# A change to a kernel

A Trainium2 kernel in raw Bass. Each change is traced through the code before it is run; then its result is given, and at the end why.

## The inputs

From the reference program:

~~~python
kernel_name = 'mk_audio_tower_d4_tok_audfeat1024_r4_0fc6c4'
~~~

The reference program's inputs, by name, type and shape:

~~~text
x: float32 [32, 375, 80]
L0_tok_W1: float32 [640, 256]
L0_tok_b1: float32 [256]
L0_tok_W2: float32 [256, 256]
L0_tok_b2: float32 [256]
L0_tok_gamma: float32 [256]
L0_tok_beta: float32 [256]
L0_attn_ln_g: float32 [256]
L0_attn_ln_b: float32 [256]
L0_attn_w_qkv: float32 [768, 256]
L0_attn_b_qkv: float32 [768]
L0_attn_w_ent: float32 [1, 256]
L0_attn_b_ent: float32 [1]
L0_attn_w_out: float32 [256, 256]
L0_attn_b_out: float32 [256]
L0_ffn_weight_int8: int8 [256, 256]
L0_ffn_weight_scale: float32 [256, 1]
L0_ffn_bias: float32 [256]
L1_attn_Wqkv: float32 [256, 768]
L1_attn_bqkv: float32 [768]
L1_attn_Wproj: float32 [256, 256]
L1_attn_bproj: float32 [256]
L1_ffn_w_freq_real: float32 [256, 256]
L1_ffn_w_freq_imag: float32 [256, 256]
L1_ffn_bias: float32 [256]
L2_attn_w_attn: float32 [256, 768]
L2_attn_w_proj: float32 [256, 256]
L2_attn_lambda_q1: float32 [8]
L2_attn_lambda_q2: float32 [8]
L2_attn_lambda_k1: float32 [8]
L2_attn_lambda_k2: float32 [8]
L2_attn_gamma: float32 [16]
L2_ffn_Wr: float32 [256, 8]
L2_ffn_W1: float32 [8, 256, 1024]
L2_ffn_W2: float32 [8, 1024, 256]
L3_attn_W_in: float32 [256, 1024]
L3_attn_conv_w: float32 [512, 4]
L3_attn_conv_b: float32 [512]
L3_attn_W_x: float32 [512, 48]
L3_attn_W_dt: float32 [16, 512]
L3_attn_b_dt: float32 [512]
L3_attn_A_log: float32 [512, 16]
L3_attn_D: float32 [512]
L3_attn_W_out: float32 [512, 256]
L3_attn_gamma: float32 [256]
L3_attn_beta: float32 [256]
L3_ffn_gw1: float32 [64, 256]
L3_ffn_gb1: float32 [64]
L3_ffn_gw2: float32 [8, 64]
L3_ffn_gb2: float32 [8]
L3_ffn_qWm: float32 [256, 256]
L3_ffn_qU: float32 [8, 256, 16]
L3_ffn_qS: float32 [8, 16]
L3_ffn_qV: float32 [8, 16, 256]
L3_ffn_qb: float32 [256]
L3_ffn_kWm: float32 [256, 256]
L3_ffn_kU: float32 [8, 256, 16]
L3_ffn_kS: float32 [8, 16]
L3_ffn_kV: float32 [8, 16, 256]
L3_ffn_kb: float32 [256]
L3_ffn_vWm: float32 [256, 256]
L3_ffn_vU: float32 [8, 256, 16]
L3_ffn_vS: float32 [8, 16]
L3_ffn_vV: float32 [8, 16, 256]
L3_ffn_vb: float32 [256]
L3_ffn_oWm: float32 [256, 256]
L3_ffn_oU: float32 [8, 256, 16]
L3_ffn_oS: float32 [8, 16]
L3_ffn_oV: float32 [8, 16, 256]
L3_ffn_ob: float32 [256]
~~~

## The kernel

This version passes the check below. Parts that the changes do not touch are left out, as marked.

~~~python
import math
from contextlib import ExitStack
import numpy as np
import concourse.bass as bass
from concourse import mybir
F32 = mybir.dt.float32
BF16 = mybir.dt.bfloat16
I8 = mybir.dt.int8
I32 = mybir.dt.int32
U32 = mybir.dt.uint32
ACT = mybir.ActivationFunctionType
ALU = mybir.AluOpType
AX = mybir.AxisListType
P = 128
# ... lines 15 to 17 left out
T = 93
# ... lines 19 to 22 left out
GT = GU * T
HEADS, HD = 16, 16
MASKED = -1.0e30
ROUND = 1.5 * 2.0 ** 23
class Chain:
    def __init__(self, eng, sem, base=0):
        self.eng, self.sem, self.base = eng, sem, base
    def link(self, ins):
        self.base = self.base + 1
        ins.then_inc(self.sem, 1)
        self.eng.wait_ge(self.sem, self.base)
class Scope:
# ... lines 35 to 43 left out
    def sb(self, name, shape, dt=F32):
        return self.stack.enter_context(self.nc.sbuf_tensor(f"{self.name}_{name}", shape, dt))
    def ps(self, name, shape, dt=F32):
        return self.stack.enter_context(self.nc.psum_tensor(f"{self.name}_{name}", shape, dt))
    def sem(self, name):
        self.semaphores.append(self.nc.alloc_semaphore(f"{self.name}_{name}"))
        return self.semaphores[-1]
def constants(nc, top, shared):
    shared["ident"] = ident = top.sb("ident", [P, P])
    shared["ident16"] = ident16 = top.sb("ident16", [P, P], BF16)
# ... lines 54 to 56 left out
    shared["sent"] = nc.dram_tensor("moe_sent", (TILES * ROWS, D), F32, kind="Internal").ap()
    with Scope(nc, "const") as s:
        filled = s.sem("filled")
        with nc.Block() as block:
            @block.gpsimd
            def _(pool):
# ... lines 63 to 66 left out
                pool.affine_select(out=ident[:, :], in_=ident[:, :], compare_op=ALU.not_equal, fill=1.0, base=0,
                                   pattern=[[-1, P]], channel_multiplier=1).then_inc(filled, 1)
            @block.vector
            def _(dve):
                dve.wait_ge(filled, 4)
                dve.tensor_copy(ident16[:, :], ident[:, :]).then_inc(filled, 1)
                dve.wait_ge(filled, 5)
def tokenizer(nc, shared, dram):
# ... lines 75 to 77 left out
    rows = [P, P, BLOCK - 2 * P]
    with Scope(nc, "tok") as s:
# ... lines 80 to 106 left out
        with nc.Block() as block:
            @block.sync
            def _(sync):
                for half in range(2):
                    for c in range(3):
                        sync.dma_start(w1[0:rows[c], half, c, :],
                                       dram["tok_W1"][half, c * P:c * P + rows[c], :]).then_inc(w_loaded, 16)
# ... lines 114 to 117 left out
            def _(act):
                for part in range(4):
                    for c in range(3):
                        act.dma_start(frames[0:rows[c], c, 8 * part:8 * part + 8, :],
                                      dram["frames"][c * P:c * P + rows[c], 8 * part:8 * part + 8, :]
                                      ).then_inc(frames_loaded[part], 16)
# ... lines 124 to 140 left out
            def _(pe):
                pe.wait_ge(w_loaded, 7 * 16)
                def layers(g):
                    for m in range(DC):
                        pe.wait_ge(first_relu, 2 * g)
                        for n in range(6):
                            half, c = n // 3, n % 3
                            mm = pe.matmul(ps1[:, m, 0:GT], w1[0:rows[c], half, c, m * P:(m + 1) * P],
                                           frames[0:rows[c], c, bass.ds(g * GU, GU), half:half + T],
# ... lines 150 to 158 left out
                for part in range(4):
                    pe.wait_ge(frames_loaded[part], 48)
                    with pe.Fori(0, G // 4) as i:
                        layers(G // 4 * part + i)
# ... lines 163 to 214 left out
def norm_statistics_dve(dve, n, source, eps, first_only=False):
# ... lines 216 to 226 left out
    steps.base = 3
# ... lines 228 to 237 left out
def norm_root_pool(pool, n, minus_half):
    pool.wait_ge(n.spread, 1)
    for part in (slice(0, GU), slice(GU, B)):
        pool.tensor_tensor(n.rstd[0:T, part], n.tmp[0:T, 0, part], minus_half[0:T, part], ALU.pow).then_inc(n.rooted, 1)
# ... lines 242 to 266 left out
                       scale=1.0 if scale is None else scale[:, c:c + 1]).then_inc(n.xT_ready, 1)
class Attention:
    def __init__(self, s, maps, causal, exp_scale):
        self.maps, self.causal, self.exp_scale = maps, causal, exp_scale
        self.width = D // maps
        self.variants = P // 2 // self.width
        self.units = maps // 4
        self.banks_o = maps // HEADS
        self.q_all = s.sb("q_all", [P, DC, B * T])
        self.k_all = s.sb("k_all", [P, DC, B * T])
        self.v = s.sb("v", [P, B, HEADS, HD + 1])
# ... lines 278 to 297 stand in the diff
        self.ps_g = s.ps("general", [P, 2, 512])
        self.const_ready = s.sem("att_const")
        self.q_done = s.sem("q_done")
        self.k_done = s.sem("k_done")
        self.v_done = s.sem("v_done")
        self.q_ready = s.sem("q_ready")
        self.k_ready = s.sem("k_ready")
        self.v_ready = s.sem("v_ready")
        self.v_gated = None
        self.ranks_ready = None
# ... lines 308 to 313 stand in the diff
        self.scoredT = s.sem("scoredT")
        self.probs_ready = s.sem("probs_ready")
        self.weighed = s.sem("weighed")
        self.outputs_read = s.sem("outputs_read")
        self.ctx_ready = s.sem("ctx_ready")
        self.ctx_turned = s.sem("ctx_turned")
        self.ctxT_ready = s.sem("ctxT_ready")
        self.out_done = s.sem("out_done")
        self.added = s.sem("added")
        self.biased = s.sem("biased")
        self.half_split = s.sem("half_split")
        self.step = s.sem("att_step")
    def place(self, w):
        pair, half = w // 2, w % 2
        pairs = self.units // 2 // DC
        return pair // pairs, half, pair % pairs * 4
    def first_map(self, w):
        c, half, v = self.place(w)
        return (2 * c + half) * self.variants + v
def over_utterances(eng, body):
    body(0, 0, True, False)
    with eng.Fori(0, B // 2 - 1) as i:
        for j in range(2):
            body(2 * i + j + 1, 1 - j, False, False)
    body(B - 1, 1, False, True)
# ... lines 339 to 374 stand in the diff
    dve.sem_inc(a.outputs_read, 3 - a.banks_o)
def attention_constants_ready(a):
    return 10 if a.causal else 6
def attention_pool(pool, a, root=None):
    pool.wait_ge(a.step, 1)
    pool.wait_ge(a.q_ready, DC * G)
    pool.wait_ge(a.k_ready, DC * G)
    def cut(b, buf, c):
        pool.wait_ge(a.scoredT, a.units * b + (c + 1) * a.units // DC)
        pool.tensor_tensor(a.q[:, buf, c, :, :],
                           a.q_all[:, c, bass.ds(b * T, T)].unsqueeze(1).broadcast_to([P, a.variants, T]),
# ... lines 386 to 396 left out
    cut(2, 0, 0)
    with pool.Fori(0, B // 2 - 2) as i:
        for j in range(2):
            step(2 * i + j + 1, 1 - j)
    step(B - 3, 1)
    cut(B - 1, 1, 1)
    if root is not None:
        for b in (B - 3, B - 2, B - 1):
            root(b)
def attention_pe(pe, a, ident, ident16, w_out, before_out=None, extra_out=None):
# ... lines 407 to 449 stand in the diff
            pe.wait_ge(a.outputs_read, b + 1)
        pe.wait_ge(a.probs_ready, b * a.units + (w + 3))
        for j in range(4):
            m = a.first_map(w) + j
            if a.banks_o == 1:
                h, bank = m, buf
            else:
                h, bank = m // 2, m % 2
            mm = pe.matmul(a.ps_o[0:T, bank, h * (HD + 1):(h + 1) * (HD + 1)], a.probs[0:T, w % 4, j * T:(j + 1) * T],
                           a.v[0:T, b, h, :], start=True, stop=True, skip_group_check=True)
        mm.then_inc(a.weighed, 1)
    def turn_ctx(b, buf, first):
        pe.wait_ge(a.ctx_ready, b + 1)
        if not first:
# ... lines 464 to 466 left out
        for c in range(DC):
            mm = pe.transpose(a.ps_g[:, 1, c * T:(c + 1) * T], a.ctx[0:T, buf, c * P:(c + 1) * P], ident[0:T, 0:T])
        mm.then_inc(a.ctx_turned, 1)
    def project(b, first, last):
        pe.wait_ge(a.ctxT_ready, b + 1)
        if not first:
            pe.wait_ge(a.added, b)
        if not last:
            pe.wait_ge(a.maxT_ready, b + 2)
        if before_out is not None:
            before_out(b)
        for c in range(DC):
            mm = pe.matmul(a.ps_g[0:T, 0, 0:D], a.ctxT[:, c, :], w_out[:, c, :], start=(c == 0),
# ... lines 480 to 483 left out
    def utterance(b, buf, first, last, second=False):
        pairs = a.units // 2
        for p in range(pairs):
            if not last:
                scores(b + 1, 1 - buf, p)
            if p == pairs - 1 and not first:
# ... lines 490 to 494 left out
            if p == pairs - 1 and not first:
                project(b - 1, second, False)
        weigh(b, buf, a.units - 2)
        weigh(b, buf, a.units - 1)
# ... lines 499 to 501 left out
    for p in range(a.units // 2):
# ... lines 503 to 507 left out
def attention_act(act, a, ctx_scale=None, extra=None):
    def ctx_t(b):
        act.wait_ge(a.ctx_turned, b + 1)
        act.wait_ge(a.out_done, b)
        if ctx_scale is None:
            act.activation(a.ctxT[:, :, :], a.ps_g[:, 1, 0:DC * T], ACT.Copy).then_inc(a.ctxT_ready, 1)
        else:
            act.activation(a.ctxT[:, :, :], a.ps_g[:, 1, 0:DC * T], ACT.Copy,
                           scale=ctx_scale).then_inc(a.ctxT_ready, 1)
    def utterance(b, buf, first, last):
        for w in range(a.units):
            n = b * a.units + w
            act.wait_ge(a.scoredT, n + (2 * a.units + 1))
            act.wait_ge(a.weighed, n + 1)
            act.activation(a.probs[0:T, w % 4, :], a.ps_t[0:T, w % 2, 0:GT], ACT.Exp,
                           scale=a.exp_scale).then_inc(a.probs_ready, 1)
            if w == a.units - 3 and not first:
                ctx_t(b - 1)
                if extra is not None:
                    extra(b - 1)
    over_utterances(act, utterance)
    ctx_t(B - 1)
# ... lines 530 to 551 stand in the diff
            steps.begin(b)
        if p < len(contexts):
            contexts[p](b, buf)
        if p == len(contexts) - 1:
            steps.end()
        if p == len(contexts) and finish is not None:
            finish(b, buf)
# ... lines 559 to 566 stand in the diff
            split(b + 1)
        if not first:
            add(b - 1)
        if not last:
# ... lines 571 to 578 stand in the diff
    for p in range(a.units // 2):
        behind(B - 1, 1, p)
    add(B - 1)
    if shared is not None:
        measure_dve(dve, shared, B - 1, a.added, B)
class GroupSteps:
    def __init__(self, eng, sem, base, per):
        self.eng, self.sem, self.base, self.per = eng, sem, base, per
    def begin(self, g):
        self.g, self.n = g, 0
        return self
    def link(self, ins):
        self.n += 1
        ins.then_inc(self.sem, 1)
        self.eng.wait_ge(self.sem, self.g * self.per + (self.base + self.n))
    def end(self):
        assert self.n == self.per, (self.n, self.per)
def load_rows(eng, tile, vector, sem, rows=T):
    eng.dma_start(tile, vector.partition_broadcast(rows)).then_inc(sem, 16)
def project_group_pe(pe, a, n, g, last, w_qkv, v_cols, ident):
    pe.wait_ge(n.xT_ready, 2 * g + 2)
    for what, (bank, done, read) in enumerate(((a.ps_s, a.q_done, a.q_ready), (a.ps_t, a.k_done, a.k_ready))):
# ... lines 601 to 608 left out
    for u in range(GU):
        values_free_pe(pe, a, g, u)
        for c in range(DC):
            mm = pe.matmul(a.ps_g[0:T, u % 2, 0:v_cols], n.xT[:, c, u * T:(u + 1) * T],
# ... lines 613 to 619 left out
def queries_keys_act(act, a, g, q_bias, k_bias):
    for kept, bank, done, ready, bias in ((a.q_all, a.ps_s, a.q_done, a.q_ready, q_bias),
                                          (a.k_all, a.ps_t, a.k_done, a.k_ready, k_bias)):
# ... lines 623 to 626 left out
def gated_attention(nc, shared, dram):
    hidden, ident, ident16, minus_half = (shared[k] for k in ("hidden", "ident", "ident16", "minus_half"))
    TEMPERATURE, OUT_SCALE, EPS, EPS2 = 0.1, 0.1, 1e-5, 1e-6
    with Scope(nc, "gattn") as s:
        n = Norm(s, shared["stat"])
        a = Attention(s, HEADS, True, 1.0 / (math.sqrt(HD) * TEMPERATURE))
# ... lines 633 to 646 left out
        with nc.Block() as block:
# ... lines 648 to 684 left out
            def _(pe):
# ... lines 686 to 689 left out
                attention_pe(pe, a, ident, ident16, w_out)
            @block.vector
            def _(dve):
# ... lines 693 to 708 left out
                def group(g, last):
# ... lines 710 to 712 left out
                    for u in range(GU):
                        dve.wait_ge(a.v_done, GU * g + u + 1)
                        steps.link(dve.tensor_tensor(gate[0:T, 0, u:u + 1], a.ps_g[0:T, u % 2, D:D + 1], b_ent[0:T, :],
                                                     ALU.add))
                        dve.tensor_tensor(a.v[0:T, GU * g + u, :, 0:HD],
                                          a.ps_g[0:T, u % 2, 0:D].rearrange("p (h e) -> p h e", h=HEADS),
                                          v_bias[0:T, :].rearrange("p (h e) -> p h e", h=HEADS),
                                          ALU.add).then_inc(a.v_ready, 1)
                    dve.sem_inc(gate_in, 1)
# ... lines 722 to 732 left out
                def context(b, buf):
                    outputs = a.ps_o[0:T, buf, 0:HEADS * (HD + 1)].rearrange("p (h e) -> p h e", h=HEADS)
                    steps.link(dve.reciprocal(a.rden[0:T, 0, :], outputs[:, :, HD]))
                    steps.link(dve.tensor_tensor(a.ctx[0:T, buf, :].rearrange("p (h e) -> p h e", h=HEADS),
                                                 outputs[:, :, 0:HD],
                                                 a.rden[0:T, 0, :].unsqueeze(2).broadcast_to([T, HEADS, HD]), ALU.mult))
                    dve.sem_inc(a.ctx_ready, 1)
                    dve.sem_inc(a.outputs_read, 1)
                contexts = (context,)
                def add(b):
                    dve.wait_ge(a.out_done, b + 1)
                    dve.tensor_tensor(summed[0:T, :], a.ps_g[0:T, 0, 0:D], o_bias[0:T, :], ALU.add).then_inc(a.biased, 1)
# ... lines 745 to 749 left out
def quantised_linear(nc, shared, dram):
    hidden, ident, ident16, minus_half = (shared[k] for k in ("hidden", "ident", "ident16", "minus_half"))
    TE = T + 1
    with Scope(nc, "quant") as s:
# ... lines 754 to 766 left out
        ps_t = s.ps("turned", [P, 512])
        ps_y = s.ps("product", [P, GU, D])
        w_loaded, w_ready, x1_ready, found, most_ready, step, rounded, xq_turned, xqT_ready, multiplied, scaled_ready, added = (
            s.sem(k) for k in ("w_loaded", "w_ready", "x1_ready", "found", "most_ready", "step", "rounded", "xq_turned",
                               "xqT_ready", "multiplied", "scaled_ready", "added"))
        with nc.Block() as block:
# ... lines 773 to 779 left out
            def _(pool):
                pool.memset(most[:, :], 0.0).then_inc(most_ready, 1)
                norm_root_pool(pool, n, minus_half)
                pool.wait_ge(found, 1)
                pool.partition_all_reduce(most[:, 1:2], most[:, 0:1], P, bass.bass_isa.ReduceOp.max).then_inc(most_ready, 1)
            @block.scalar
            def _(act):
                with act.Fori(0, G) as g:
                    act.wait_ge(xq_turned, g + 1)
                    act.wait_ge(multiplied, g)
                    act.activation(xqT[:, :], ps_t[:, :].bitcast(BF16)[:, 0:GU * DC * TE], ACT.Copy).then_inc(xqT_ready, 1)
            @block.tensor
            def _(pe):
                def turn(g):
                    pe.wait_ge(rounded, g + 1)
                    for k in range(GU * DC):
                        mm = pe.transpose(ps_t[:, :].bitcast(BF16)[:, k * TE:k * TE + T],
                                          xq[0:T, k // DC, k % DC * P:(k % DC + 1) * P], ident16[0:T, 0:T])
                    mm.then_inc(xq_turned, 1)
                def group(g, last):
# ... lines 800 to 803 left out
                    for u in range(GU):
                        for c in range(DC):
                            k = DC * u + c
                            mm = pe.matmul(ps_y[0:T, u, :], xqT[:, k * TE:k * TE + T], w[:, c, :], start=(c == 0),
                                           stop=(c == DC - 1), skip_group_check=True)
# ... lines 809 to 813 left out
            def _(dve):
                norm_statistics_dve(dve, n, hidden, 1e-5)
                with dve.Fori(0, G) as g:
# ... lines 817 to 822 left out
                    dve.tensor_reduce(largest[0:T, at], x1[0:T, at, :], AX.X, ALU.max, apply_absolute_value=True).then_inc(step, 1)
# ... lines 824 to 829 left out
                dve.tensor_reduce(most[0:T, 0:1], largest[0:T, :], AX.X, ALU.max).then_inc(found, 1)
# ... lines 831 to 861 left out
def frequency_linear(nc, shared, dram):
    hidden, ident, minus_half = (shared[k] for k in ("hidden", "ident", "minus_half"))
    with Scope(nc, "freq") as s:
# ... lines 865 to 873 left out
        ps_t = s.ps("turned", [P, 2, 512])
# ... lines 875 to 877 left out
        with nc.Block() as block:
# ... lines 879 to 889 left out
            def _(act):
# ... lines 891 to 900 left out
                with act.Fori(0, G) as g:
                    act.wait_ge(y_done, GU * g)
                    norm_group_act(act, n, g, ps_t)
            @block.tensor
            def _(pe):
                pe.wait_ge(w_loaded, 80)
                pe.wait_ge(prepared, 3)
                for k, terms in enumerate((((0, dft[:, 0]), (1, dft[:, 1])), ((1, dft[:, 0]), (0, minus_sin)))):
                    for row in range(DC):
                        if k:
                            pe.wait_ge(fold_ready, row + 1)
                        for t, (part, right) in enumerate(terms):
                            for c in range(DC):
                                mm = pe.matmul(ps_y[:, row, 0:D], w_freq[:, part, c, row * P:(row + 1) * P], right[:, c, :],
# ... lines 915 to 917 left out
                for row in range(DC):
                    for t in range(2):
                        for c in range(DC):
                            mm = pe.matmul(ps_y[:, row, 0:D], folded[:, t, c, row * P:(row + 1) * P], back[:, t, c, :],
# ... lines 922 to 924 left out
                norm_group_pe(pe, n, 0, ps_t, ident)
                def group(g, last):
                    pe.wait_ge(n.xT_ready, 2 * g + 2)
                    for u in range(GU):
                        if u == GU - 1 and not last:
                            norm_group_pe(pe, n, g + 1, ps_t, ident)
# ... lines 931 to 962 left out
def layer1_attention(nc, shared, dram):
    hidden, ident, ident16, minus_half = (shared[k] for k in ("hidden", "ident", "ident16", "minus_half"))
    TP = 96
    qkv = nc.dram_tensor("qkv_rows", (B, 3, TP, D), F32, kind="Internal").ap()
    with Scope(nc, "rattn") as s:
        n = Norm(s, shared["stat"])
        a = Attention(s, HEADS, True, 1.0 / math.sqrt(HD))
        w_qkv = s.sb("w_qkv", [P, DC, 3 * D])
        bias = s.sb("bias", [P, 3 * D])
        rows = s.sb("rows", [P, 2, 3, D])
# ... lines 973 to 980 left out
        def product(u, bank, size):
            return (a.ps_o, a.ps_g)[u % 2][0:T, bank, 0:size]
        with nc.Block() as block:
            @block.sync
            def _(sync):
# ... lines 986 to 989 left out
                def gather(g, j):
# ... lines 991 to 995 left out
                    for u in range(GU):
                        for part in range(3):
                            start = ((g * GU + u) * 3 + part) * (TP * D)
                            sync.dma_start(heads[0:TP, j, u, part, :].rearrange("p (h e) -> p h e", h=HEADS),
                                           bass.AP(qkv.tensor, start, [[HD, TP], [T * HD, HEADS], [1, HD]])
# ... lines 1001 to 1016 left out
            def _(act):
                def turned(kept, done, ready, g):
                    for m in range(DC):
                        act.wait_ge(done, DC * g + (m + 1))
                        act.activation(kept[:, m, bass.ds(g * GT, GT)], a.ps_t[:, m, 0:GT], ACT.Copy).then_inc(ready, 1)
                def group(g, j, last):
                    if g >= 2:
                        turned(a.q_all, a.q_done, a.q_ready, g - 2)
                    if not last:
                        act.wait_ge(y_done, GU * (g + 1))
                        norm_group_act(act, n, g + 1, a.ps_s)
                    if g >= 2:
                        turned(a.k_all, a.k_done, a.k_ready, g - 2)
                norm_group_act(act, n, 0, a.ps_s)
# ... lines 1031 to 1036 left out
            def _(pe):
                def turn(what, done, before, count, g, j):
                    pe.wait_ge(heads_loaded[j], 16 * 3 * GU // 2 * (g - j) + 16 * 3 * GU)
                    for m in range(DC):
                        if before is not None:
                            pe.wait_ge(before, count + m)
                        for u in range(GU):
                            mm = pe.transpose(a.ps_t[:, m, u * T:(u + 1) * T], heads[0:T, j, u, what, m * P:(m + 1) * P],
# ... lines 1045 to 1050 left out
                def group(g, j, last):
                    pe.wait_ge(n.xT_ready, 2 * g + 2)
                    for u in range(GU):
                        if u == GU - 1 and not last:
                            norm_group_pe(pe, n, g + 1, a.ps_s, ident)
# ... lines 1056 to 1067 left out
                norm_group_pe(pe, n, 0, a.ps_s, ident)
# ... lines 1069 to 1075 left out
                attention_pe(pe, a, ident, ident16, w_out)
            @block.vector
            def _(dve):
# ... lines 1079 to 1084 left out
                def values(g, j):
                    dve.wait_ge(heads_loaded[j], 16 * 3 * GU // 2 * (g - j) + 16 * 3 * GU)
                    for u in range(GU):
                        dve.tensor_copy(a.v[0:T, GU * g + u, :, 0:HD],
                                        heads[0:T, j, u, 2, :].rearrange("p (h e) -> p h e", h=HEADS)).then_inc(a.v_ready, 1)
# ... lines 1090 to 1108 left out
                def context(b, buf):
                    outputs = a.ps_o[0:T, buf, 0:HEADS * (HD + 1)].rearrange("p (h e) -> p h e", h=HEADS)
                    steps.link(dve.reciprocal(a.rden[0:T, 0, :], outputs[:, :, HD]))
                    steps.link(dve.tensor_tensor(a.ctx[0:T, buf, :].rearrange("p (h e) -> p h e", h=HEADS),
                                                 outputs[:, :, 0:HD],
                                                 a.rden[0:T, 0, :].unsqueeze(2).broadcast_to([T, HEADS, HD]), ALU.mult))
                    dve.sem_inc(a.ctx_ready, 1)
                    dve.sem_inc(a.outputs_read, 1)
                contexts = (context,)
                def add(b):
                    dve.wait_ge(a.out_done, b + 1)
                    dve.tensor_tensor(summed[0:T, :], a.ps_g[0:T, 0, 0:D], o_bias[0:T, :], ALU.add).then_inc(a.biased, 1)
# ... lines 1121 to 1124 left out
def differential_attention(nc, shared, dram):
    hidden, ident, ident16, minus_half = (shared[k] for k in ("hidden", "ident", "ident16", "minus_half"))
    LAMBDA_INIT, EPS = 0.8 - 0.6 * math.exp(0.0), 1e-5
    MAPS = 2 * HEADS
    with Scope(nc, "dattn") as s:
# ... lines 1130 to 1137 left out
        square = s.sb("square", [P, 3, HEADS])
# ... lines 1139 to 1142 left out
        with nc.Block() as block:
# ... lines 1144 to 1156 left out
            def _(pool):
                norm_root_pool(pool, n, minus_half)
                attention_constants_pool(pool, a)
                def root(b):
                    pool.wait_ge(ms_ready, b + 1)
                    pool.tensor_tensor(square[0:T, 2, :], square[0:T, 1, :], minus_half[0:T, 0:HEADS],
# ... lines 1163 to 1181 left out
            def _(pe):
# ... lines 1183 to 1186 left out
                attention_pe(pe, a, ident, ident16, w_out)
            @block.vector
            def _(dve):
# ... lines 1190 to 1194 left out
                for k in range(2):
                    steps.link(dve.tensor_tensor(lam[0:T, 2 * k, :], lam[0:T, 2 * k, :], lam[0:T, 2 * k + 1, :], ALU.mult))
                    dve.tensor_reduce(lam_s[0:T, k:k + 1], lam[0:T, 2 * k, :], AX.X, ALU.add).then_inc(lam_summed, 1)
# ... lines 1198 to 1202 left out
                def group(g, last):
                    if not last:
                        norm_group_dve(dve, n, g + 1, hidden)
                    for u in range(GU):
                        dve.wait_ge(a.v_done, GU * g + u + 1)
                        dve.tensor_copy(a.v[0:T, GU * g + u, :, 0:HD],
                                        a.ps_g[0:T, u % 2, 0:D].rearrange("p (h e) -> p h e", h=HEADS)).then_inc(a.v_ready, 1)
                over_groups(dve, group)
                steps = GroupSteps(dve, a.step, 5, 6)
                d0, d1 = (diff[0:T, k, :].rearrange("p (h e) -> p h e", h=HEADS) for k in range(2))
                wide = lambda x: x.unsqueeze(2).broadcast_to([T, HEADS, HD])
                def context(b, buf):
                    first, second = (a.ps_o[0:T, k, 0:HEADS * (HD + 1)].rearrange("p (h e) -> p h e", h=HEADS)
                                     for k in range(2))
                    dve.reciprocal(a.rden[0:T, 0, :], first[:, :, HD])
                    steps.link(dve.reciprocal(a.rden[0:T, 1, :], second[:, :, HD]))
                    steps.link(dve.tensor_scalar(a.rden[0:T, 1, :], a.rden[0:T, 1, :], minus_lambda, None, ALU.mult))
                    dve.tensor_tensor(d0, first[:, :, 0:HD], wide(a.rden[0:T, 0, :]), ALU.mult)
                    dve.tensor_tensor(d1, second[:, :, 0:HD], wide(a.rden[0:T, 1, :]), ALU.mult).then_inc(a.outputs_read, 1)
                def difference(b, buf):
# ... lines 1223 to 1225 left out
                    steps.link(dve.tensor_reduce(square[0:T, 0, :], d1, AX.X, ALU.add))
                    steps.link(dve.tensor_scalar(square[0:T, 1, :], square[0:T, 0, :], 1.0 / HD, EPS, ALU.mult, ALU.add))
                    dve.sem_inc(ms_ready, 1)
                contexts = (context, difference)
                def finish(b, buf):
                    dve.wait_ge(rms_ready, b + 1)
                    dve.tensor_tensor(a.ctx[0:T, buf, :].rearrange("p (h e) -> p h e", h=HEADS), d0,
                                      wide(square[0:T, 2, :]), ALU.mult).then_inc(a.ctx_ready, 1)
                def add(b):
                    dve.wait_ge(a.out_done, b + 1)
                    dve.tensor_tensor(hidden[0:T, b, :], a.ps_g[0:T, 0, 0:D], hidden[0:T, b, :], ALU.add).then_inc(a.added, 1)
                dve.wait_ge(a.const_ready, attention_constants_ready(a))
                attention_dve(dve, a, steps, contexts, add, finish, shared)
def choose_two_dve(dve, s, steps, score, score2d, rows, wide_shape, restart, work, chosen):
    top, hit, rank, first = work["top"], work["hit"], work["rank"], work["first"]
    flat = lambda x: x[rows, :, :].rearrange("p b e -> p (b e)")
    left = score
    for k in range(2):
        steps.link(dve.tensor_reduce(top[rows, :], left[rows, :, :], AX.X, ALU.max))
# ... lines 1245 to 1247 left out
        steps.link(dve.scalar_tensor_tensor(first[k][rows, :, :], rank[rows, :, :], 1.0, hit[rows, :, :],
                                            ALU.is_equal, ALU.mult))
        if k == 0:
            steps.link(dve.scalar_tensor_tensor(work["left"][rows, :, :], first[0][rows, :, :], MASKED,
# ... lines 1252 to 1279 left out
def dispatch(nc, shared, dram, w1, w2, slot, share, expert):
# ... lines 1281 to 1283 left out
    with Scope(nc, "route") as s:
# ... lines 1285 to 1304 left out
        sem = {k: s.sem(k) for k in names}
# ... lines 1306 to 1315 left out
        with nc.Block() as block:
# ... lines 1317 to 1330 left out
            def _(pool):
# ... lines 1332 to 1339 left out
                pool.affine_select(out=lower[:, :], in_=lower[:, :], compare_op=ALU.is_ge, fill=0.0, base=-1,
                                   pattern=[[1, T]], channel_multiplier=-1).then_inc(const_ready, 1)
# ... lines 1342 to 1352 left out
            def _(act):
                def high(k):
# ... lines 1355 to 1386 left out
            def _(dve):
                norm_statistics_dve(dve, n, hidden, 1e-5, True)
                norm_group_dve(dve, n, 0, hidden)
                def low(k):
# ... lines 1391 to 1413 left out
                dve.sem_inc(chosen_ready, 1)
# ... lines 1415 to 1457 left out
def expert_tiles(nc, shared, w1, w2, slot, share, expert, back):
# ... lines 1459 to 1461 left out
    with Scope(nc, "tiles") as s:
# ... lines 1463 to 1472 left out
        sem = {k: s.sem(k) for k in names}
# ... lines 1474 to 1487 left out
        with nc.Block() as block:
# ... lines 1489 to 1580 left out
            def _(dve):
                dve.sem_inc(y_copied, 1)
# ... lines 1583 to 1630 left out
def state_space(nc, shared, dram):
    hidden, ident, minus_half = (shared[k] for k in ("hidden", "ident", "minus_half"))
    CH, N, TAPS, RANK = 512, 16, 4, 16
# ... lines 1634 to 1640 left out
    with Scope(nc, "ssm") as s:
# ... lines 1642 to 1682 left out
        sem = {k: s.sem(k) for k in names}
# ... lines 1684 to 1697 left out
        with nc.Block() as block:
            @block.sync
            def _(sync):
# ... lines 1701 to 1712 left out
                def group(g, j, last):
# ... lines 1714 to 1720 left out
                    if not last:
                        sync.wait_ge(dbx_ready, N * (g + 1) + 1)
                        sync.sem_inc(b_free, 1)
# ... lines 1724 to 1727 left out
            def _(pool):
                pool.sem_inc(dbx_ready, 7)
# ... lines 1730 to 1735 left out
                pool.affine_select(out=pick[:, :, :], in_=pick[:, :, :], compare_op=ALU.not_equal, fill=1.0, base=-(RANK + N),
                                   pattern=[[-1, N], [0, P]], channel_multiplier=1).then_inc(const_ready, 1)
# ... lines 1738 to 1759 left out
            def _(act):
# ... lines 1761 to 1765 left out
                def evacuate(g, j, m):
# ... lines 1767 to 1775 left out
                    elif use == "dbc":
# ... lines 1777 to 1780 left out
                        act.sem_inc(dbc_ready, 1)
# ... lines 1782 to 1827 left out
            def _(pe):
# ... lines 1829 to 1838 left out
                def ahead(g, j, k):
# ... lines 1840 to 1869 left out
                    if use == "T1":
                        pe.wait_ge(n.turned, GU * g + GU)
                        pe.sem_inc(misc_done, 1)
# ... lines 1873 to 1904 left out
            def _(dve):
                dve.sem_inc(scanned, 8)
                dve.sem_inc(y_acc, 2)
                dve.sem_inc(hc_ready, 4)
# ... lines 1909 to 1943 left out
                def epilogue(g, j):
                    steps.begin(g)
                    used(dve, group_done, g)
                    for half in range(2):
                        dve.wait_ge(out_done, 2 * g + half + 1)
                        rows = lambda x: x[0:T, 2 * half:2 * half + 2, :].rearrange("p u d -> p (u d)")
                        dve.tensor_tensor(rows(res), ps_y[0:T, 512 * half:512 * half + 512], rows(xns[j]), ALU.add).then_inc(out_taken, 1)
                    for half in range(2):
                        dve.wait_ge(out_taken, 2 * g + half + 1)
# ... lines 1953 to 2021 left out
def expert_attention(nc, shared, dram):
    hidden, ident, ident16, minus_half = (shared[k] for k in ("hidden", "ident", "ident16", "minus_half"))
    E, R, GH = 8, 16, 64
    Q, K, V, O = range(4)
    with Scope(nc, "eattn") as s:
# ... lines 2027 to 2060 left out
        with nc.Block() as block:
# ... lines 2062 to 2095 left out
            def _(act):
                act.wait_ge(w_loaded, 16 * LOADS)
                act.wait_ge(n.turned, B)
                act.activation(pooled[:, :, :], a.ps_s[:, 1, 0:DC * B], ACT.Copy).then_inc(pooled_ready, 1)
# ... lines 2100 to 2124 left out
            def _(pe):
# ... lines 2126 to 2140 left out
                pe.matmul(a.ps_t[0:B, 0, 0:E], gate_h[:, :], gw2[:, :], start=True, stop=True).then_inc(gates_done, 1)
                pe.wait_ge(wide_ready, 1)
                pe.transpose(a.ps_t[:, 1, 0:B], wide[0:B, :, :], ident[0:B, 0:B]).then_inc(gates_done, 1)
# ... lines 2144 to 2187 left out
            def _(dve):
# ... lines 2189 to 2212 left out
                base = steps.base
# ... lines 2214 to 2225 left out
                def context(b, buf):
# ... lines 2227 to 2231 left out
                    dve.sem_inc(a.ctx_ready, 1)
                    dve.sem_inc(a.outputs_read, 1)
                contexts = (context,)
                def add(b):
                    dve.wait_ge(a.out_done, b + 1)
                    dve.tensor_tensor(summed[0:T, :], a.ps_g[0:T, 0, 0:D], o_bias[0:T, :], ALU.add).then_inc(a.biased, 1)
# ... lines 2238 to 2263 left out
        U, V, S = (out[f"L3_ffn_{p}{m}"] for m in "UVS")
# ... lines 2265 to 2287 left out
~~~

## The check

Each version is built for the chip and then run in the instruction-level simulator with its race detector on. The run must end, and the outputs must be finite and agree with the reference within bounds. A version can fail by a data race, a semaphore race, a deadlock, NaN or inf, wrong values, a read of memory that it has not written, or a refusal by the build. The simulator fills memory that was never written with NaN and refuses most reads of bytes that still belong to an earlier tile. The race detector takes semaphore waits and drains, with what follows from them, as order. Queue order serves between TensorE's matmuls and transposes, except in the row-tile case below; on another engine it does not order a compute instruction's write after an earlier compute instruction's read, whatever the distance. It also counts as data races, when nothing orders them, two engines on one PSUM bank and 32-partition quadrant, reads included; two matmuls from different row tiles of one tiling mode into one bank and quadrant; and two Pool instructions in which different Q7 cores both read or both write the same 16 partitions, the cores being counted from each operand's start partition. A wait on an engine's compute instruction covers its earlier compute instructions. Most reads of SBUF or PSUM bytes last written under another tensor's name are refused, padding included.

## Change 1, to the kernel above

~~~diff
--- before.py
+++ after.py
@@ -278,20 +278,18 @@
         self.q = s.sb("q", [P, 2, DC, self.variants, T])
         self.k = s.sb("k", [P, 2, DC, T])
         self.only = s.sb("only", [P, self.variants])
-        self.sel = s.sb("sel", [P, maps, T], BF16)
+        self.parts = maps // HEADS
+        self.sel = s.sb("sel", [P, HEADS, T], BF16)
         self.negmax = s.sb("negmax", [P, maps])
-        self.split_width = 2 * maps if maps == HEADS else 2 * maps + 2
-        self.split = s.sb("split", [P, self.split_width], BF16)
-        self.merged = causal and 2 * maps + T <= P
-        self.maxT = s.sb("maxT", [P, T], BF16)
+        self.split = s.sb("split", [P, self.parts, 2 * HEADS], BF16)
+        self.maxT = s.sb("maxT", [P, self.parts, T], BF16)
         self.probs = s.sb("probs", [P, 4, GT])
         self.rden = s.sb("rden", [P, self.banks_o, HEADS])
         self.ctx = s.sb("ctx", [P, 2, D])
         self.ctxT = s.sb("ctxT", [P, DC, T])
         if causal:
             self.mask_q = s.sb("mask_q", [P, 4, T], BF16)
-            if not self.merged:
-                self.mask_k = s.sb("mask_k", [P, 4, T], BF16)
+            self.masked = s.sb("masked", [P, 2, 4, T])
         self.ps_s = s.ps("scores", [P, 2, 512])
         self.ps_t = s.ps("scoresT", [P, 2, 512])
         self.ps_o = s.ps("outputs", [P, 2, 512])
@@ -308,6 +306,7 @@
         self.cut_ready = s.sem("cut_ready")
         self.scored = s.sem("scored")
         self.maxed = s.sem("maxed")
+        self.scores_masked = s.sem("scores_masked")
         self.split_ready = s.sem("split_ready")
         self.max_turned = s.sem("max_turned")
         self.maxT_ready = s.sem("maxT_ready")
@@ -339,36 +338,27 @@
 def attention_constants_pool(pool, a):
     pool.memset(a.sel[:, :, :], 0.0).then_inc(a.const_ready, 1)
     pool.memset(a.v[:, :, :, HD:HD + 1], 1.0).then_inc(a.const_ready, 1)
-    pool.memset(a.maxT[:, :], 0.0).then_inc(a.const_ready, 1)
-    pool.memset(a.split[:, :], 0.0).then_inc(a.const_ready, 1)
+    pool.memset(a.maxT[:, :, :], 0.0).then_inc(a.const_ready, 1)
+    pool.memset(a.split[:, :, :], 0.0).then_inc(a.const_ready, 1)
     pool.wait_ge(a.const_ready, 4)
     for part in range(2):
         pool.affine_select(out=a.sel[:, :, :], in_=a.sel[:, :, :], compare_op=ALU.not_equal, fill=1.0,
-                           base=-part * a.maps, pattern=[[-1, a.maps], [0, T]],
+                           base=-part * HEADS, pattern=[[-1, HEADS], [0, T]],
                            channel_multiplier=1).then_inc(a.const_ready, 1)
         pool.wait_ge(a.const_ready, 5 + part)
     if a.causal:
-        masks = [(a.mask_q[:, :, :], -1, 0, [0, 4])]
-        if a.merged:
-            masks.append((a.maxT[:, :], 1, 2 * a.maps, None))
-        else:
-            masks.append((a.mask_k[:, :, :], 1, 0, [0, 4]))
-        for m, _, first, _ in masks:
-            if not first:
-                pool.memset(m, 0.0).then_inc(a.const_ready, 1)
-        pool.wait_ge(a.const_ready, 7 if a.merged else 8)
-        for m, sign, first, maps in masks:
-            pool.affine_select(out=m, in_=m, compare_op=ALU.is_ge, fill=MASKED, base=sign * first,
-                               pattern=([maps] if maps else []) + [[sign, T]], channel_multiplier=-sign
-                               ).then_inc(a.const_ready, 1)
-        if a.merged:
-            pool.affine_select(out=a.sel[:, :, :], in_=a.sel[:, :, :], compare_op=ALU.not_equal, fill=1.0,
-                               base=-2 * a.maps, pattern=[[0, a.maps], [-1, T]],
-                               channel_multiplier=1).then_inc(a.const_ready, 1)
+        pool.memset(a.mask_q[:, :, :], 0.0).then_inc(a.const_ready, 1)
+        pool.wait_ge(a.const_ready, 7)
+        for m, sign, first, maps in ((a.mask_q, -1, 0, 4), (a.maxT, 1, 2 * HEADS, a.parts)):
+            pool.affine_select(out=m[:, :, :], in_=m[:, :, :], compare_op=ALU.is_ge, fill=MASKED, base=sign * first,
+                               pattern=[[0, maps], [sign, T]], channel_multiplier=-sign).then_inc(a.const_ready, 1)
+        pool.affine_select(out=a.sel[:, :, :], in_=a.sel[:, :, :], compare_op=ALU.not_equal, fill=1.0,
+                           base=-2 * HEADS, pattern=[[0, HEADS], [-1, T]], channel_multiplier=1).then_inc(a.const_ready, 1)
 def attention_constants_dve(dve, a, ident):
     rows = ident[:, :].rearrange("p (h v e) -> p v h e", h=2, v=a.variants)
     dve.tensor_reduce(a.only[:, :], rows, AX.XY, ALU.add).then_inc(a.step, 1)
     dve.sem_inc(a.maxed, 2)
+    dve.sem_inc(a.scores_masked, 2)
     dve.sem_inc(a.probs_ready, 2)
     dve.sem_inc(a.weighed, 4)
     dve.sem_inc(a.scoredT, 2 * a.units)
@@ -407,43 +397,37 @@
     def scores(b, buf, p):
         if 2 * p % (a.units // DC) == 0:
             pe.wait_ge(a.cut_ready, DC * b + (2 * p * DC // a.units + 1))
-        pe.wait_ge(a.maxed, b * a.units + (2 * p + 2))
-        if a.causal:
-            for half in range(2):
-                pe.matmul(a.ps_s[0:T, half, 0:GT], ident16[:, 0:T], a.mask_q[:, :, :], start=True, stop=False,
-                          skip_group_check=True)
+        pe.wait_ge(a.scores_masked if a.causal else a.maxed, b * a.units + (2 * p + 2))
         for j in range(4):
             for half in range(2):
                 c, _, v = a.place(2 * p + half)
                 rows = slice(half * P // 2, (half + 1) * P // 2)
                 mm = pe.matmul(a.ps_s[0:T, half, j * T:(j + 1) * T], a.q[rows, buf, c, v + j, :], a.k[rows, buf, c, :],
-                               start=not a.causal, stop=True, skip_group_check=True)
+                               start=True, stop=True, skip_group_check=True)
                 if j == 3:
                     mm.then_inc(a.scored, 1)
     def turn_max(b, first):
         pe.wait_ge(a.split_ready, b + 1)
         if not first:
             pe.wait_ge(a.added, b - 1)
-        pe.transpose(a.ps_g[0:a.split_width, 0, :].bitcast(BF16)[:, 0:T], a.split[0:T, :],
-                     ident16[0:T, 0:T]).then_inc(a.max_turned, 1)
+        for part in range(a.parts):
+            mm = pe.transpose(a.ps_g[0:2 * HEADS, 0, :].bitcast(BF16)[:, part * P:part * P + T], a.split[0:T, part, :],
+                              ident16[0:T, 0:T])
+        mm.then_inc(a.max_turned, 1)
     def scores_t(b, buf, p):
         pe.wait_ge(a.probs_ready, b * a.units + (2 * p + 2))
-        masked = a.causal and not a.merged
-        if masked:
-            for half in range(2):
-                pe.matmul(a.ps_t[0:T, half, 0:GT], ident16[:, 0:T], a.mask_k[:, :, :], start=True, stop=False,
-                          skip_group_check=True)
         for half in range(2):
             c, _, v = a.place(2 * p + half)
             rows = slice(half * P // 2, (half + 1) * P // 2)
-            pe.matmul(a.ps_t[0:T, half, 0:GT], a.k[rows, buf, c, :], a.q[rows, buf, c, v:v + 4, :], start=not masked,
+            pe.matmul(a.ps_t[0:T, half, 0:GT], a.k[rows, buf, c, :], a.q[rows, buf, c, v:v + 4, :], start=True,
                       stop=False, skip_group_check=True)
         if p == 0:
             pe.wait_ge(a.maxT_ready, b + 1)
         for half in range(2):
             for j in range(4):
-                mm = pe.matmul(a.ps_t[0:T, half, j * T:(j + 1) * T], a.sel[:, a.first_map(2 * p + half) + j, :],
-                               a.maxT[:, :], start=False, stop=True, skip_group_check=True)
+                part, row = divmod(a.first_map(2 * p + half) + j, HEADS)
+                mm = pe.matmul(a.ps_t[0:T, half, j * T:(j + 1) * T], a.sel[:, row, :], a.maxT[:, part, :],
+                               start=False, stop=True, skip_group_check=True)
             mm.then_inc(a.scoredT, 1)
     def weigh(b, buf, w):
         if w == 0:
@@ -530,22 +514,34 @@
     if extra is not None:
         extra(B - 1)
 def attention_dve(dve, a, steps, contexts, add, finish=None, shared=None):
-    def maximum(b, w):
-        dve.wait_ge(a.scored, b * a.units + (w + 1))
-        dve.tensor_reduce(a.negmax[0:T, a.first_map(w):a.first_map(w) + 4],
-                          a.ps_s[0:T, w % 2, 0:GT].rearrange("p (j t) -> p j t", j=4), AX.X, ALU.max,
-                          negate=True).then_inc(a.maxed, 1)
+    def maxima(b, p):
+        for w in (2 * p, 2 * p + 1):
+            dve.wait_ge(a.scored, b * a.units + (w + 1))
+            if a.causal:
+                dve.tensor_tensor(a.masked[0:T, w % 2, :, :], a.ps_s[0:T, w % 2, 0:GT].rearrange("p (j t) -> p j t", j=4),
+                                  a.mask_q[0:T, :, :], ALU.add).then_inc(a.scores_masked, 1)
+        for w in (2 * p, 2 * p + 1):
+            if a.causal:
+                dve.wait_ge(a.scores_masked, b * a.units + (w + 3))
+                found = a.masked[0:T, w % 2, :, :]
+            else:
+                found = a.ps_s[0:T, w % 2, 0:GT].rearrange("p (j t) -> p j t", j=4)
+            dve.tensor_reduce(a.negmax[0:T, a.first_map(w):a.first_map(w) + 4], found, AX.X, ALU.max,
+                              negate=True).then_inc(a.maxed, 1)
     def split(b):
         dve.wait_ge(a.maxed, 2 + (b + 1) * a.units)
-        dve.tensor_copy(a.split[0:T, 0:a.maps], a.negmax[0:T, :]).then_inc(a.half_split, 1)
+        high, low = (a.split[0:T, :, k * HEADS:(k + 1) * HEADS] for k in range(2))
+        negmax = a.negmax[0:T, :].rearrange("p (a m) -> p a m", a=a.parts)
+        dve.tensor_copy(high, negmax).then_inc(a.half_split, 1)
         dve.wait_ge(a.half_split, b + 1)
-        dve.tensor_tensor(a.split[0:T, a.maps:2 * a.maps], a.negmax[0:T, :], a.split[0:T, 0:a.maps],
+        dve.tensor_tensor(low, negmax, high,
                           ALU.subtract).then_inc(a.split_ready, 1)
         dve.wait_ge(a.split_ready, b + 1)
     def max_t(b):
         dve.wait_ge(a.max_turned, b + 1)
         dve.wait_ge(a.scoredT, a.units * (b + 2))
-        dve.tensor_copy(a.maxT[0:2 * a.maps, :], a.ps_g[0:2 * a.maps, 0, :].bitcast(BF16)[:, 0:T]).then_inc(a.maxT_ready, 1)
+        dve.tensor_copy(a.maxT[0:2 * HEADS, :, :], a.ps_g[0:2 * HEADS, 0, :].bitcast(BF16).rearrange("p (a t) -> p a t", t=P)
+                        [:, 0:a.parts, 0:T]).then_inc(a.maxT_ready, 1)
     def behind(b, buf, p):
         if p == 0:
             dve.wait_ge(a.weighed, 4 + a.units * (b + 1))
@@ -559,8 +555,7 @@
     def utterance(b, buf, first, last):
         for p in range(a.units // 2):
             if not last:
-                maximum(b + 1, 2 * p)
-                maximum(b + 1, 2 * p + 1)
+                maxima(b + 1, p)
             if not first:
                 behind(b - 1, 1 - buf, p)
         if not last:
@@ -571,8 +566,8 @@
             max_t(b + 1)
         if not first and shared is not None:
             measure_dve(dve, shared, b - 1, a.added, b)
-    for w in range(a.units):
-        maximum(0, w)
+    for p in range(a.units // 2):
+        maxima(0, p)
     split(0)
     max_t(0)
     over_utterances(dve, utterance)
~~~

### Trace

1. Hunks in order.
   - Constructor: `sel` becomes `[P, HEADS, T]`, `split` `[P, parts, 2 * HEADS]` and `maxT` `[P, parts, T]`. `merged` and `mask_k` go. An SBUF buffer `masked` `[P, 2, 4, T]` in F32 is added when causal.
   - Semaphore `scores_masked` is added.
   - `attention_constants_pool`: one mask memset, then selects on `mask_q`, `maxT` and `sel`.
   - `attention_constants_dve`: `scores_masked` is seeded with 2.
   - `scores`: the mask matmuls go, the wait moves from `maxed` to `scores_masked` when causal, and `start=True` is used.
   - `turn_max`: one transpose per part, at bf16 column `part * P` of `ps_g` bank 0.
   - `scores_t`: the `mask_k` matmuls go, and `sel`/`maxT` are indexed by `divmod`.
   - `attention_dve`: `maximum` becomes `maxima(b, p)` with a masking add into `masked[w % 2]`. `split` and `max_t` are reshaped, and both callers change.

2. Constant counts. `const_ready` gets 4 memsets, 2 selects (6), the `mask_q` memset (7), two selects (9) and the `sel` select (10). `attention_constants_ready` returns 10 when causal and 6 otherwise, so the counts agree. The select on `maxT` follows `pool.wait_ge(a.const_ready, 4)`, the `mask_q` select follows the wait for 7, and the last `sel` select follows the wait for 6.

3. Mask contents. For `maxT` the affine value is 32 - p + t. Rows 0 to 31 always keep zero. Row 32 + k is filled with MASKED where t < k, which hides later keys from a query. `sel` carries a one at row 32 + t of each head, so each key row picks its own mask row. Rows 125 to 127 of `maxT` are MASKED, but `sel` is zero there and the product is zero. For `mask_q`, sign -1 gives value p - t, so keys t > p are filled. The values are right.

4. Parts. With 16 maps, parts is 1, and with 32 maps it is 2. `divmod(m, 16)` gives the part and row, and `split` places part a's high half in columns 0 to 15 and its low half in 16 to 31. After the transpose those are rows 0 to 31, matching `sel` rows m and 16 + m.

   The transposes write bf16 columns 0 to 92 and 128 to 220. The Trainium skill's PSUM page says a 2-byte transpose writes in pairs, with an odd last slot paired with zero. That spoils only column 93 or 221, which `[:, 0:a.parts, 0:T]` does not read. A later transpose clears bits and not data, so the first part survives. The `max_t` view has 1024 bf16 as 8 by 128, with partitions 0 to 31 on both sides. It closes.

5. Legality and space. The new `dve.tensor_tensor` takes one PSUM input, `ps_s`, and one SBUF input, `mask_q`, and writes fp32 SBUF. That keeps within the one PSUM tensor input allowed to a Vector instruction. `masked` costs 2 * 4 * 93 * 4 = 2976 bytes per partition. In the 32-map case `sel` gives back 2976 and `mask_k` 744. The total elsewhere cannot be formed from the printed lines, and the growth is small.

6. Does PE overwrite `ps_s` too early? Take units = 4. `scores(0, 0)` waits for `scores_masked` 2, the seed. `scores(0, 1)` waits for 4, meaning both adds of pair 0 have completed. `scores(1, 0)` waits for 6, meaning all four adds of utterance 0. Only the adds read `ps_s` when causal, so the PSUM banks are safe. The reduce no longer touches PSUM.

7. Is `masked` written before it is read? Reduce w waits for `b * a.units + (w + 3)`. For b = 0, w = 0 that is 3, the seed plus the first add; for w = 1 it is 4. The read after write is ordered in every trip.

8. Is `masked` read before it is overwritten? The buffer has two slots indexed by `w % 2`, so the adds of pair p + 1 overwrite what the reduces of pair p read. The head of `attention_dve` now runs `for p in range(a.units // 2): maxima(0, p)`. In gated attention, built with `Attention(s, HEADS, True, ...)`, units = 16 // 4 = 4, so there are two trips.

   Vector queue, in order:
   - wait `scored` 1; add w0 into `masked[0]`; wait `scored` 2; add w1 into `masked[1]`;
   - wait `scores_masked` 3; reduce w0 reads `masked[0]`, increments `maxed`;
   - wait `scores_masked` 4; reduce w1 reads `masked[1]`, increments `maxed`;
   - wait `scored` 3; add w2 writes `masked[0]`.

   Does any wait before add w2 cover reduce w0? The only waits between them are `scores_masked` 4 and `scored` 3. `scores_masked` 4 comes from add w1, which stands before reduce w0 in the queue and so covers nothing later.

9. Does `scored` 3 carry the order through PE? It is raised by `scores(0, 1)`, whose wait is `scores_masked` 4. That again proves only adds w0 and w1. In the old code PE waited for `maxed`, which proved the reduces; that link is gone for causal scopes. Its other wait, `cut_ready`, comes from Pool, and the printed `cut` waits for `scoredT`, which says nothing of the reduces. Lines 503 to 507 around PE's first scores are left out, but PE cannot pass `turn_max(0)` before `split(0)`, which comes later on the Vector queue. No printed line orders reduce w0 before add w2.

10. Does queue order serve? By the check, on an engine other than TensorE queue order does not order a compute instruction's write after an earlier compute instruction's read, whatever the distance. Reduce w0's read of `masked[0]` and add w2's write to it are therefore unordered, and so are reduce w1 and add w3 on `masked[1]`.

11. Other trips. At the boundary, `split(0)` waits for `maxed` 2 + 4 = 6, so the last pair's reduces are proved before `maxima(1, 0)`. In `body(0, 0, True, False)` there is no `behind`, so `maxima(1, 0)` and `maxima(1, 1)` run back to back and repeat the gap. In a middle trip, `behind(b - 1, 1 - buf, 0)` runs `context`, whose `steps.link` waits on later Vector instructions and so covers the reduces. The prologue and first body are thus enough for the fault, and they lie on every schedule.

12. Remaining places. `negmax` is rewritten only after `split` ends with a wait on `split_ready`, which covers both its readers. `maxT` is rewritten after `scoredT` reaches `a.units * (b + 2)`, unchanged. No wait is left short of increments, since `maxed` still gets one per w, so no deadlock appears.

13. Weighing. Values, counts, shapes and banks hold. The one fault is the reuse of `masked` against reads that only the Vector queue precedes, met first in the first causal attention scope. The forecast is a data race on `masked`, between the reduces of pair 0 and the adds of pair 1.

Verdict before the run: it fails with a data race (chance of passing: 6 in 100).

### Result

The version failed with a data race.

~~~text
RaceCondition: Single-core race (core 0)
WRITE(gattn_masked) without proper synchronization with prior op READ(gattn_masked) which is DVE instruction #257, but this WRITE is only synchronized with DVE instructions through #256.
Prior Instruction I-1872 : DVE TensorReduce wait:S[gattn_scores_masked]>=3 out=[dt.float32@gattn_negmax_set:[[16, 93], [1, 4]]] in=[dt.float32@gattn_masked_set:[[744, 93], [93, 4], [1, 93]]] op=AluOpType.max axis=AxisListType.X negate=True  update:S[gattn_maxed]++1
Current Instruction I-1876 : DVE TensorTensor wait:S[gattn_scored]>=3 out=[dt.float32@gattn_masked_set:[[744, 93], [1, 372]]] in=[dt.float32@gattn_scores_set:[[1024, 93], [1, 372]], dt.bfloat16@gattn_mask_q_set:[[372, 93], [1, 372]]] op=AluOpType.add  update:S[gattn_scores_masked]++1
~~~

## Trying a fix

Steps 8 to 10 found this fault. Instruction #257, reduce w0 behind `scores_masked` 3, reads `masked[0]`; I-1876, add w2 behind `scored` 3, overwrites it, proved only through #256, add w1. `maxima` needs a `maxed` wait per pair, which also covers the repeats of step 11.

~~~diff
--- before.py
+++ after.py
@@ -516,4 +516,6 @@
 def attention_dve(dve, a, steps, contexts, add, finish=None, shared=None):
     def maxima(b, p):
+        if a.causal:
+            dve.wait_ge(a.maxed, b * a.units + (2 * p + 2))
         for w in (2 * p, 2 * p + 1):
             dve.wait_ge(a.scored, b * a.units + (w + 1))
~~~

`maxed` starts at 2 and gains one per reduce, so the new wait is met exactly when every reduce before pair p has completed. Both slots of `masked` are then free, in the prologue, the loop and across utterances. All counted increments stand earlier in the same Vector queue, so no deadlock arises, and none is left uncounted. No space is added. The remaining risk is a second fault in the reshaped `split`, `maxT` or `sel`, which the first stop may have hidden. Chance of passing: 88 in 100.

The patched version passed the check.

The run confirms that every reuse of `masked` is now ordered and that no fault which the check finds hid behind the first; the patched version was not run on a chip. The patch cures the fault. Its one wait per pair also holds add w2 behind reduce w1, which reads the other slot. A wait before each add, at `b * a.units + (w + 1)`, would serve with less order. The reshaped tiles passed together, not each alone.

## Why change 1 failed

The deciding rule is the check's: outside TensorE, queue order does not order a compute instruction's write after an earlier compute instruction's read. Before the change there was no `masked`, and PE's `scores` waited on `maxed` before it refilled the banks that the reduces read.

Chip: not run. The Trainium skill's PSUM page calls the Vector queue strict FIFO, and its VectorE page measures a stale read after a write, which is the other direction. Whether the unpatched version would do harm on a chip is not settled here.

The trace in hindsight. Steps 8 to 10 decided it and hold. Step 6 is false in "Only the adds read `ps_s` when causal": `queries_keys_act` is handed `a.ps_s` as a bank for the queries in the earlier phase; the claim holds only inside the attention phase. Step 11's cover of a middle trip is told for pair 0, which is enough with two pairs. In differential attention `behind` runs `finish` at `p == 2`, and its printed lines wait only on `rms_ready`, which does not prove the reduces of pair 2; if that scope is causal, which a left-out line decides, its middle trips repeat the gap too, and the patch's wait covers them. The first result settles that neither the left-out lines around PE's first scores nor `cut` ordered the read before the write. Steps 3 and 4, on the `maxT` masks and the per-part layout, were not settled by the failure; the patched version keeps that layout and passed the check, which bears them out as a whole.

To carry over. When masking moves to a buffer between an add and a reduce on the Vector engine, and the producer's wait moves from the reduce's semaphore to the add's, check that each slot's next write is ordered after its last reduce, by a wait or an explicit drain, or by what follows from one.
